# A change to a kernel

A Trainium2 kernel in Tile for eight cores. Each change is traced through the code before it is run; then its result is given, and at the end why.

## The reference

~~~python
import numpy as np
import jax
import jax.numpy as jnp
def _softmax(x, axis=-1):
    return jax.nn.softmax(x, axis=axis)
def _gelu(x):
    return jax.nn.gelu(x, approximate=True)
def _silu(x):
    return jax.nn.silu(x)
def _sigmoid(x):
    return jax.nn.sigmoid(x)
def _layernorm(x, axis=-1, eps=1e-05):
    m = jnp.mean(x, axis=axis, keepdims=True)
    v = jnp.var(x, axis=axis, keepdims=True)
    return (x - m) / jnp.sqrt(v + eps)
def _scatter_add(tgt, idx, src, axis=0):
    return tgt.at[idx].add(src)
def _segment_sum(src, seg, n):
    return jax.ops.segment_sum(src, seg, n)
kernel_name = 'mk_prb_d1_jaxref_r4_e9536c'
def setup_float32(seed: int=0):
    np.random.seed(seed)
    _w = jnp.asarray
    def _L0_attn_setup():
        import jax, jax.numpy as jnp
        import numpy as np
        D_MODEL = 256
        N_HEADS = 16
        D_HEAD = D_MODEL // N_HEADS
        B, T = (2, 512)
        EPS = 1e-05
        key = jax.random.key(0)
        ks = jax.random.split(key, 5)
        s = 1.0 / np.sqrt(D_MODEL)
        return {'x': jax.random.normal(ks[0], (B, T, D_MODEL), dtype=jnp.float32), 'W_q': jax.random.normal(ks[1], (D_MODEL, D_MODEL), dtype=jnp.float32) * s, 'W_k': jax.random.normal(ks[2], (D_MODEL, D_MODEL), dtype=jnp.float32) * s, 'W_v': jax.random.normal(ks[3], (D_MODEL, D_MODEL), dtype=jnp.float32) * s, 'W_o': jax.random.normal(ks[4], (D_MODEL, D_MODEL), dtype=jnp.float32) * s, 'gn_weight': jnp.ones((D_MODEL,), dtype=jnp.float32), 'gn_bias': jnp.zeros((D_MODEL,), dtype=jnp.float32)}
    _L0_attn_in = _L0_attn_setup()
    def _L0_ffn_setup():
        import jax, jax.numpy as jnp
        import numpy as np
        D, H, O, E, TOPK = (256, 1024, 256, 8, 2)
        B, L = (2, 512)
        ROUTE_SCALE = 1.0
        key = jax.random.key(0)
        ks = jax.random.split(key, 7)
        gb = float(np.sqrt(6.0 / (E + D)))
        return {'x': jax.random.normal(ks[0], (B, L, D), dtype=jnp.float32), 'gate_w': jax.random.uniform(ks[1], (E, D), jnp.float32, -gb, gb), 'gate_b': jnp.zeros((E,), jnp.float32), 'w1': jax.random.normal(ks[2], (E, D, H), jnp.float32) * 0.02, 'b1': jnp.zeros((E, H), jnp.float32), 'w2': jax.random.normal(ks[3], (E, H, O), jnp.float32) * 0.02, 'b2': jnp.zeros((E, O), jnp.float32)}
    _L0_ffn_in = _L0_ffn_setup()
    _d = {'L0_attn_x': _L0_attn_in['x'], 'L0_attn_W_q': _L0_attn_in['W_q'], 'L0_attn_W_k': _L0_attn_in['W_k'], 'L0_attn_W_v': _L0_attn_in['W_v'], 'L0_attn_W_o': _L0_attn_in['W_o'], 'L0_attn_gn_weight': _L0_attn_in['gn_weight'], 'L0_attn_gn_bias': _L0_attn_in['gn_bias'], 'L0_ffn_gate_w': _L0_ffn_in['gate_w'], 'L0_ffn_gate_b': _L0_ffn_in['gate_b'], 'L0_ffn_w1': _L0_ffn_in['w1'], 'L0_ffn_b1': _L0_ffn_in['b1'], 'L0_ffn_w2': _L0_ffn_in['w2'], 'L0_ffn_b2': _L0_ffn_in['b2']}
    _x0 = _d['L0_attn_x']
    _d['L0_attn_x'] = jax.random.normal(jax.random.fold_in(jax.random.key(0), 1), (4, 1024, 256), dtype=_x0.dtype)
    del _x0
    return _d
def reference_float32(L0_attn_x, L0_attn_W_q, L0_attn_W_k, L0_attn_W_v, L0_attn_W_o, L0_attn_gn_weight, L0_attn_gn_bias, L0_ffn_gate_w, L0_ffn_gate_b, L0_ffn_w1, L0_ffn_b1, L0_ffn_w2, L0_ffn_b2):
    def _L0_attn_ref(x, W_q, W_k, W_v, W_o, gn_weight, gn_bias):
        import jax, jax.numpy as jnp
        import numpy as np
        D_MODEL = 256
        N_HEADS = 16
        D_HEAD = D_MODEL // N_HEADS
        B, T = (2, 512)
        EPS = 1e-05
        b, t, dm = x.shape
        h, dh = (N_HEADS, D_HEAD)
        gammas = 1.0 - 2.0 ** (-5.0 - jnp.arange(h, dtype=jnp.float32))
        q = (x @ W_q.T).reshape(b, t, h, dh)
        k = (x @ W_k.T).reshape(b, t, h, dh)
        v = (x @ W_v.T).reshape(b, t, h, dh)
        idx = jnp.arange(t)
        diff = idx[:, None] - idx[None, :]
        pow_ = jnp.maximum(diff, 0).astype(jnp.float32)
        decay = jnp.where(diff >= 0, gammas[:, None, None] ** pow_, 0.0)
        scale = jnp.sqrt(jnp.float32(dh))
        attn = jnp.einsum('bihd,bjhd->bhij', q, k) * decay[None] / scale
        y = jnp.einsum('bhij,bjhd->bihd', attn, v)
        mean = y.mean(axis=(1, 3), keepdims=True)
        var = y.var(axis=(1, 3), keepdims=True)
        yn = (y - mean) / jnp.sqrt(var + EPS)
        yn = yn.reshape(b, t, dm) * gn_weight + gn_bias
        return yn @ W_o.T
    def _L0_ffn_ref(x, gate_w, gate_b, w1, b1, w2, b2):
        import jax, jax.numpy as jnp
        import numpy as np
        D, H, O, E, TOPK = (256, 1024, 256, 8, 2)
        B, L = (2, 512)
        ROUTE_SCALE = 1.0
        Bb, Ll, Dd = x.shape
        N = Bb * Ll
        x_flat = x.reshape(N, Dd)
        logits = x_flat @ gate_w.T + gate_b
        probs = jax.nn.softmax(logits * ROUTE_SCALE, axis=-1)
        topk_vals, topk_idx = jax.lax.top_k(probs, TOPK)
        dense_gate = jnp.zeros((N, E), probs.dtype).at[jnp.arange(N)[:, None], topk_idx].set(topk_vals)
        h = jax.nn.relu(jnp.einsum('nd,edh->neh', x_flat, w1) + b1)
        y = jnp.einsum('neh,eho->neo', h, w2) + b2
        out_flat = jnp.einsum('ne,neo->no', dense_gate, y)
        return out_flat.reshape(Bb, Ll, O)
    x = L0_attn_x
    xn = _layernorm(x, axis=-1)
    x = x + _L0_attn_ref(xn, L0_attn_W_q, L0_attn_W_k, L0_attn_W_v, L0_attn_W_o, L0_attn_gn_weight, L0_attn_gn_bias) + _L0_ffn_ref(xn, L0_ffn_gate_w, L0_ffn_gate_b, L0_ffn_w1, L0_ffn_b1, L0_ffn_w2, L0_ffn_b2)
    return x
_drawn_inputs = setup_float32
def setup_float32(seed=0):
    import zlib
    import numpy as np
    out = dict(_drawn_inputs(seed))
    spreads = {'L0_attn_gn_weight': (1.0, 0.2),
     'L0_attn_gn_bias': (0.0, 0.1),
     'L0_ffn_gate_b': (0.0, 0.721),
     'L0_ffn_b1': (0.0, 0.474),
     'L0_ffn_b2': (0.0, 0.1)}
    factors = {}
    for name, (base, spread) in spreads.items():
        noise = np.random.default_rng([zlib.crc32(name.encode()), seed]).standard_normal(out[name].shape)
        drawn = base * np.exp(spread * noise) if base else spread * noise
        out[name] = jnp.asarray(drawn.astype(out[name].dtype))
    for name, factor in factors.items():
        out[name] = (out[name] * factor).astype(out[name].dtype)
    return out
def setup_inputs():
    return {k: jnp.asarray(v).astype(jnp.bfloat16) for k, v in setup_float32(0).items()}
def reference(**inputs):
    out = reference_float32(**{k: v.astype(jnp.float32) for k, v in inputs.items()})
    return jax.tree.map(lambda v: v.astype(jnp.bfloat16), out)
~~~

## The kernel

This version passes the check below. Lines that stand in the diff are not repeated here, as marked.

~~~python
import math
from contextlib import ExitStack
import ml_dtypes
import numpy as np
from concourse import bass, mybir
from concourse.libnrt import PhysicalAddress, logical_to_physical_core_id, get_dma_mask_from_physical
BF = mybir.dt.bfloat16
F32 = mybir.dt.float32
OP = mybir.AluOpType
ACTF = mybir.ActivationFunctionType
ET = mybir.EngineType
EPS = 1e-5
NE, H = 8, 1024
def input_shard_spec():
    return {"L0_attn_x": (("core_a", "core_b"), "hbm", None)}
def _tables():
    h = np.arange(16)
    lng = np.log(1.0 - 2.0 ** (-5.0 - h.astype(np.float64)))
    p = np.arange(128)
    f = {}
    hp = np.stack([p // 16, 8 + p // 16], 1)
    f["lng"] = lng[hp]
    f["nlng"] = -lng[hp]
    tok = (np.arange(4)[None, :] * 128 + p[:, None]).astype(np.float64)
    f["dktok"] = np.exp(-tok[:, :, None] * lng[None, None, :]).reshape(128, 64)
    f["par"] = np.stack([(p // 16) % 2 == 0, (p // 16) % 2 == 1], 1).astype(np.float64)
    bd = (p[:, None] // 16 == p[None, :] // 16).astype(np.float64)
    f["bd"] = bd
    f["sid"] = (np.arange(8)[None, :] * 128 + p[:, None]).astype(np.float64)
    f["bd32"] = bd / 32.0
    f["bdg"] = np.concatenate([bd * np.exp(512 * lng[hp[:, g]])[:, None] for g in range(2)], 1)
    off, cols, n = {}, [], 0
    for k, v in f.items():
        off[k] = (n, n + v.shape[1])
        n += v.shape[1]
        cols.append(v)
    fp = np.concatenate(cols, 1).astype(np.float32)
    b = {}
# ... lines 39 to 45 stand in the diff
        n += v.shape[1]
        bcols.append(v)
    return fp, off, np.concatenate(bcols, 1).astype(ml_dtypes.bfloat16), boff
def kernel(tc, ins, outs):
    nc = tc.nc
    ctx = ExitStack()
    with ctx:
        _body(ctx, tc, nc, ins, outs[0])
def _peer(arm, r):
    k = logical_to_physical_core_id(arm.logical - arm.logical % 8 + r, arm.node_id_4)
    pa = PhysicalAddress.from_phys(k, node_id=arm.node_id_4)
    return pa, get_dma_mask_from_physical(arm.pa.phys, pa.phys)
def _body(ctx, tc, nc, ins, out):
    fp, fo, bp, bo = _tables()
    cp = ctx.enter_context(tc.sbuf_pool(name="const", bufs=1))
    wk = ctx.enter_context(tc.sbuf_pool(name="work", bufs=3))
# ... lines 62 to 68 stand in the diff
    stin = cp.tile([128, 4], F32, name="stin")
    st = cp.tile([128, 4], F32, name="st")
    gat = cp.tile([128, 4, 8, 256], BF, name="gat")
    ot = cp.tile([128, 4, 256], BF, name="ot")
    cc = ctx.enter_context(tc.collective(
        replica_groups=[list(range(8))], sems=6, shared_outs=[sin[:], stin[:], gat[:]]))
    ctx.enter_context(tc.manual_schedule(engines={ET.PE, ET.Activation, ET.DVE, ET.Pool, ET.SP}))
    fdr = nc.inline_tensor(fp, name="ftab")
    bdr = nc.inline_tensor(bp, name="btab")
    xs = cp.tile([128, 4, 256], BF, name="xs")
    xd = ins["L0_attn_x"][0].rearrange("(t p) d -> p t d", p=128)
    for i in range(2):
        nc.sync.dma_start(out=xs[:, 2 * i:2 * i + 2], in_=xd[:, 2 * i:2 * i + 2])
    cb = cp.tile([128, bp.shape[1]], BF, name="cb")
    nc.scalar.dma_start(out=cb[:], in_=bdr[:, :])
    vg = cp.tile([16, 128], BF, name="vg")
    nc.scalar.dma_start(out=vg[:], in_=ins["L0_ffn_gate_w"][:, :].rearrange("e (c p) -> (e c) p", p=128))
    wn = cp.tile([128, 4, 2, 256], BF, name="wn")
    gb = cp.tile([128, 8], BF, name="gb")
    cf = cp.tile([128, fp.shape[1]], F32, name="cf")
    def loadw(en, i):
        k = "L0_attn_W_" + "qkvo"[i]
# ... lines 91 to 99 stand in the diff
    ident = B("ident")
    vn = cp.tile([128, 128], BF, name="vn")
    nc.vector.memzero(vn[:])
    it = cp.tile([128, 512], F32, name="it")
# ... lines 104 to 109 stand in the diff
    for k, r0 in [("L0_attn_gn_weight", 96), ("L0_attn_gn_bias", 98)]:
        nc.gpsimd.dma_start(out=vn[r0:r0 + 2, :], in_=ins[k][:].rearrange("(c p) -> c p", p=128))
    nc.gpsimd.iota(iota8[:], pattern=[[1, 8]], base=0, channel_multiplier=0, allow_small_or_imprecise_dtypes=True)
    nc.gpsimd.iota(io2[:], pattern=[[2, 1024]], base=0, channel_multiplier=0, allow_small_or_imprecise_dtypes=True)
    w1 = cp.tile([128, NE, 2, H], BF, name="w1")
    w2 = cp.tile([128, NE, 8, 256], BF, name="w2")
    for e in range(NE):
        nc.sync.dma_start(out=w1[:, e], in_=ins["L0_ffn_w1"][e].rearrange("(k p) h -> p k h", p=128))
        nc.sync.dma_start(out=w2[:, e], in_=ins["L0_ffn_w2"][e].rearrange("(c p) o -> p c o", p=128))
    ones = cp.tile([128, 128], BF, name="ones")
    nc.vector.memset(ones[:], 1.0)
    eps = cp.tile([128, 1], F32, name="eps")
    nc.vector.memset(eps[:], EPS)
    M = cp.tile([128, 6, 8], BF, name="M")
    nc.vector.memzero(M[:])
    ge = cp.tile([128, 8, 9], F32, name="ge")
    nc.vector.memzero(ge[:])
    vp = cp.tile([128, 4, 8, 3, 16], BF, name="vp")
    nc.gpsimd.memzero(vp[:])
    nc.gpsimd.memzero(zsend[:])
    xg = cp.tile([128, 2, 1536], BF, name="xg")
    nc.gpsimd.memzero(xg[:, :, 1024:1536])
    yg = cp.tile([128, 2, 1536], BF, name="yg")
    nc.gpsimd.memzero(yg[:, :, 0:512])
    yes = []
    for i in range(2):
        yes.append(cp.tile([128, 2, 512], BF, name="ye%d" % i))
# ... lines 137 to 144 stand in the diff
    bs = cp.tile([128, 4, 6], F32, name="bs")
    mv = cp.tile([128, 4, 2], F32, name="mv")
    rstd = cp.tile([128, 4], F32, name="rstd")
    xn = cp.tile([128, 4, 256], BF, name="xn")
    xT = cp.tile([128, 2, 512], BF, name="xT")
    xnT = cp.tile([128, 2, 512], BF, name="xnT")
    dq = cp.tile([128, 2, 512], F32, name="dq")
    dk = cp.tile([128, 2, 512], F32, name="dk")
    wT = cp.tile([128, 4, 2, 256], BF, name="wT")
    A_, V_ = nc.scalar.copy, nc.vector.tensor_copy
    def turn(src, dst, i, cpy):
        pt = bank("ptx", "b", (128, 2, 256), BF)
        for k in range(2):
            for t in range(2):
                nc.tensor.transpose(pt[:, k, t * 128:(t + 1) * 128], src[:, 2 * i + t, k * 128:(k + 1) * 128], ident)
        cpy(out=dst[:, :, i * 256:(i + 1) * 256], in_=pt[:])
    def turnw(i, tag):
        pt = bank("pt", tag, (128, 2, 256), BF)
        for m in range(2):
            for k in range(2):
                nc.tensor.transpose(pt[:, k, m * 128:(m + 1) * 128], wn[:, i, m, k * 128:(k + 1) * 128], ident)
        A_(out=wT[:, i], in_=pt[:])
    for t in range(4):
        nc.vector.bn_stats(out=bs[:, t], in_=xs[:, t])
    for t in range(4):
        nc.vector.bn_aggr(out=mv[:, t], in_=bs[:, t])
    pvg = bank("pvg", "s0", (128, 16), BF)
    turn(xs, xT, 0, A_)
    nc.tensor.transpose(pvg[:], vg[:], ident[0:16, 0:16])
    gwT = cp.tile([128, 8, 2], BF, name="gwT")
    A_(out=gwT[:], in_=pvg[:].rearrange("p (e k) -> p e k", k=2))
    turn(xs, xT, 1, V_)
    nc.scalar.activation(out=rstd[:], in_=mv[:, :, 1], func=ACTF.Ln, bias=eps[:])
    nc.scalar.activation(out=rstd[:], in_=rstd[:], func=ACTF.Exp, scale=-0.5)
    gw = gwT[:].rearrange("p e k -> p k e")
    pl = bank("pl", "y", (128, 5, 8))
    for k in range(2):
        nc.tensor.matmul(pl[:, 4], lhsT=ones[:], rhs=gw[:, k], start=k == 0, stop=k == 1)
# ... lines 183 to 191 stand in the diff
        turn(xn, xnT, i, A_)
    def decay(g):
        nc.scalar.activation(out=dq[:, g], in_=it[:], func=ACTF.Exp, scale=F("lng")[:, g:g + 1])
        nc.scalar.activation(out=dk[:, g], in_=it[:], func=ACTF.Exp, scale=F("nlng")[:, g:g + 1])
    lg = cp.tile([128, 4, 8], F32, name="lg")
    lm = cp.tile([128, 4, 8], F32, name="lm")
    G = cp.tile([128, 8], F32, name="G")
# ... lines 199 to 206 stand in the diff
    for t in range(4):
        nc.vector.max(out=m8[:, t], in_=lg[:, t])
    for t in range(4):
        nc.vector.max_index(out=i8[:, t], in_max=m8[:, t], in_values=lg[:, t])
    i8f = cp.tile([128, 8], F32, name="i8f")
    nc.vector.tensor_tensor(out=i8f[:, 0:8:2], in0=i8[:, :, 0], in1=i8[:, :, 1], op=OP.min)
    nc.vector.tensor_tensor(out=i8f[:, 1:8:2], in0=i8[:, :, 0], in1=i8[:, :, 1], op=OP.max)
    oh = cp.tile([128, 8, 8], F32, name="oh")
    gt = cp.tile([128, 8, 8], F32, name="gt")
    io_b = iota8[:].unsqueeze(1).to_broadcast([128, 8, 8])
    i8_b = i8f[:].unsqueeze(2).to_broadcast([128, 8, 8])
    nc.vector.tensor_tensor(out=oh[:], in0=io_b, in1=i8_b, op=OP.is_equal)
    Mp = cp.tile([128, 4, 8], BF, name="Mp")
# ... lines 220 to 233 stand in the diff
    tid = cp.tile([128, 8], F32, name="tid")
    prs = cp.tile([128, 8, 10], F32, name="prs")
    gm = cp.tile([128, 8, 8], F32, name="gm")
    gs = cp.tile([128, 8], F32, name="gs")
    PT = cp.tile([128, 8, 512], BF, name="PT")
    def gates():
        nc.vector.tensor_sub(out=ex[:], in0=lg[:], in1=bc(m8[:, :, 0]))
        nc.scalar.activation(out=ex[:], in_=ex[:], func=ACTF.Exp)
        nc.vector.reduce_sum(out=sm[:], in_=ex[:], axis=mybir.AxisListType.X)
        nc.vector.reciprocal(out=sm[:], in_=sm[:])
        V_(out=rt[:, :, 0:2], in_=B("tokp").rearrange("p (t s) -> p t s", s=2))
        nc.vector.tensor_mul(out=rt[:, :, 2:10], in0=ex[:], in1=bc(sm[:]))
        nc.vector.tensor_tensor(out=ge[:, :, 0:8], in0=F("sid").unsqueeze(2).to_broadcast([128, 8, 8]),
                                in1=pps[:, 0].unsqueeze(1).to_broadcast([128, 8, 8]), op=OP.is_ge)
    def slots():
        pr = bank("pr", "y", (128, 8, 10))
        for b in range(8):
            for t in range(4):
                nc.tensor.matmul(pr[:, b], lhsT=P[:, t, b * 128:(b + 1) * 128], rhs=rt[:, t], start=t == 0, stop=t == 3,
                                 skip_group_check=True)
        V_(out=prs[:], in_=pr[:])
        nc.vector.tensor_add(out=tid[:], in0=prs[:, :, 0], in1=prs[:, :, 1])
        nc.vector.tensor_sub(out=gm[:], in0=ge[:, :, 0:8], in1=ge[:, :, 1:9])
# ... lines 257 to 263 stand in the diff
    kd = cp.tile([128, 2, 512], BF, name="kd")
    kt = cp.tile([128, 4, 256], BF, name="kt")
    def proj(i, g, name):
        pq = bank(name, "b")
        for k in range(2):
            nc.tensor.matmul(pq[:], lhsT=wT[:, i, k, g * 128:(g + 1) * 128], rhs=xnT[:, k], start=k == 0, stop=k == 1)
        return pq
    def qproj(g):
        pq = proj(0, g, "pq")
        nc.vector.scalar_tensor_tensor(out=qd[:, g], in0=pq[:], scalar=0.25, in1=dq[:, g], op0=OP.mult, op1=OP.mult)
        for par in range(2):
            (nc.gpsimd if g else nc.vector).tensor_scalar(
                out=qp[:, g, :, par], in0=qd[:, g].rearrange("p (c i) -> p c i", c=4),
                scalar1=F("par")[:, par:par + 1], scalar2=None, op0=OP.mult)
    def kproj(g):
        pk = proj(1, g, "pk")
# ... lines 280 to 286 stand in the diff
        pkv = pkvs[t]
        nc.vector.tensor_mul(out=kt[:, t].rearrange("p (h d) -> p h d", h=16),
# ... lines 289 to 296 stand in the diff
    sd = cp.tile([128, 2, 4], F32, name="sd")
    slm = cp.tile([128, 4, 2, 8], F32, name="slm")
    nc.vector.tensor_mul(out=slm[:], in0=oh[:].rearrange("p (t s) e -> p t s e", s=2),
                         in1=pps[:, 1:5].unsqueeze(2).to_broadcast([128, 4, 2, 8]))
    nc.vector.reduce_sum(out=sl[:], in_=slm[:].rearrange("p t s e -> p (t s) e"), axis=mybir.AxisListType.X)
    nc.vector.scalar_tensor_tensor(out=sd[:, 0], in0=sl[:, 0:8:2], scalar=-1.0, in1=sl[:, 1:8:2], op0=OP.mult, op1=OP.subtract)
    nc.vector.tensor_sub(out=sd[:, 1], in0=sl[:, 1:8:2], in1=sl[:, 0:8:2])
    pgs = [bank("pg%d" % i, "s%d" % i) for i in range(4)]
    P = cp.tile([128, 4, 1024], BF, name="P")
    yT = cp.tile([128, 2, 512], BF, name="yT")
    P2 = yT[:].rearrange("p a b -> p (a b)")
    ad = cp.tile([128, 3, 1024], F16, name="ad")
    regs = cp.tile([1, 8, 2], mybir.dt.int32, name="regs")
    for t in range(3):
        nc.scalar.activation(out=ad[:, t], in_=io2[:], func=ACTF.Abs, bias=sd[:, 0, t:t + 1])
    nc.vector.tensor_scalar(out=P[:, 3], in0=io2[:], scalar1=0.5, scalar2=sl[:, 6:7], op0=OP.mult, op1=OP.is_equal)
    nc.vector.tensor_scalar(out=P2, in0=io2[:], scalar1=0.5, scalar2=sl[:, 7:8], op0=OP.mult, op1=OP.is_equal)
    V_(out=regs[:, :, 0], in_=pps[0:1, 0])
    nc.vector.tensor_scalar(out=regs[:, :, 1], in0=pps[0:1, 5], scalar1=1.0, scalar2=None, op0=OP.max)
    nc.vector.tensor_add(out=P[:, 3], in0=P[:, 3], in1=P2)
    for n_, t in enumerate((3, 0, 1, 2)):
        if t < 3:
            nc.vector.tensor_scalar(out=P[:, t], in0=ad[:, t], scalar1=sd[:, 1, t:t + 1], scalar2=None, op0=OP.is_equal)
            if t:
                kvout(t - 1)
        for i in range(4):
            nc.tensor.matmul(pgs[i][:], lhsT=xn[:, t, i % 2 * 128:(i % 2 + 1) * 128],
# ... lines 324 to 341 stand in the diff
                                 rhs=vp[:, j, 4 * g:4 * g + 4, 0:3:2, :], start=j == 0, stop=j == c)
        if c < 3:
# ... lines 344 to 357 stand in the diff
        srs[e] = {}
        for et, en in engs.items():
            n = en.value_load(regs[0:1, e, 1:2], min_val=1, max_val=512)
            srs[e][et] = en.shape_register(e)
            en.move_shape([srs[e][et]], [[(1, n)]])
        if e:
            offs[e] = nc.gpsimd.value_load(regs[0:1, e, 0:1], min_val=0, max_val=1024)
            xes[e] = wk.tile([128, 2, 512], BF, name="xe", tag="xe", bufs=3)
# ... lines 366 to 419 stand in the diff
    def score(g, h):
        tl = [bank("psc%d" % r, "s%d" % r, (128, 2, 2, 128)) for r in range(4)]
        for cc_ in range(2):
            c = 2 * h + cc_
            for r in range(4):
                nc.tensor.matmul(tl[r][:, cc_], lhsT=kd[32 * r:32 * r + 32, g, c * 128:(c + 1) * 128],
                                 rhs=qp[32 * r:32 * r + 32, g, c], start=True, stop=True)
        def out_(r):
            A = wk.tile([128, 2, 2, 128], BF, name="A", tag="A%d" % r, bufs=1)
            if r % 2:
                nc.vector.tensor_mul(out=A[:].rearrange("p a b c -> p (a b) c"), in0=tl[r][:].rearrange("p a b c -> p (a b) c"),
                                     in1=B("caus").unsqueeze(1).to_broadcast([128, 4, 128]))
            else:
                A_(out=A[:], in_=tl[r][:])
                nc.gpsimd.affine_select(out=A[:].rearrange("p a b c -> p (a b) c"), in_=A[:].rearrange("p a b c -> p (a b) c"),
                                        pattern=[[0, 4], [1, 128]], compare_op=OP.is_ge, fill=0.0, base=0,
                                        channel_multiplier=-1)
            As[g, h, r] = A
        return [lambda r=r: out_(r) for r in (1, 0, 3, 2)]
    def attend(g, h):
        if h == 0:
            py = pys[g] = bank("py", "y")
            nc.tensor.matmul(py[:], lhsT=sin[:, g], rhs=qd[:, g], start=True, stop=False, skip_group_check=True)
            for c in range(1, 4):
                nc.tensor.matmul(py[:, c * 128:(c + 1) * 128], lhsT=S[:, c - 1, g], rhs=qd[:, g, c * 128:(c + 1) * 128],
                                 start=False, stop=False, skip_group_check=True)
        py = pys[g]
        for cc_ in range(2):
            c = 2 * h + cc_
            for par in range(2):
                for r in (1, 3, 0, 2):
                    nc.tensor.matmul(py[32 * r:32 * r + 32, c * 128:(c + 1) * 128],
                                     lhsT=vp[:, c, 4 * g + r].rearrange("p s d -> p (s d)")[:, par * 16:par * 16 + 32],
                                     rhs=As[g, h, r][:, cc_, par], start=False, stop=h == 1 and cc_ == 1 and par == 1, skip_group_check=True)
    def inter(g):
        py = pys[g]
        A_(out=yT[:, g], in_=py[:])
        nc.vector.bn_stats(out=ybs[:, g], in_=py[:])
        nc.vector.bn_aggr(out=ysb[:, g], in_=ybs[:, g])
        V_(out=st[:, 2 * g:2 * g + 1], in_=ysb[:, g, 0:1])
        nc.vector.scalar_tensor_tensor(out=st[:, 2 * g + 1:2 * g + 2], in0=ysb[:, g, 0:1], scalar=ysb[:, g, 0:1],
# ... lines 461 to 505 stand in the diff
        me = arm.logical % 8
# ... lines 507 to 517 stand in the diff
    b_ = cp.tile([128, 2], F32, name="b_")
    yn = cp.tile([128, 2, 512], BF, name="yn")
    nc.vector.tensor_add(out=st2[:], in0=st[:], in1=stin[:])
    pst = bank("pst", "y", (128, 4))
    nc.tensor.matmul(pst[:], lhsT=F("bd32"), rhs=st2[:], start=True, stop=True)
    V_(out=hs[:], in_=pst[:].rearrange("p (g s) -> p g s", g=2))
    nc.vector.tensor_mul(out=a_[:], in0=hs[:, :, 0], in1=hs[:, :, 0])
# ... lines 525 to 550 stand in the diff
        for j in range(2):
            for m in range(2):
                nc.tensor.transpose(pt[:, j, m * 128:(m + 1) * 128], yg[:, m, (b + j) * 128:(b + j + 1) * 128], ident)
        (A_ if b % 4 else V_)(out=ys[:, b:b + 2], in_=pt[:])
    for t in range(4):
        for b in range(8):
            nc.tensor.matmul(pos[t][:], lhsT=PT[:, b, t * 128:(t + 1) * 128], rhs=ys[:, b], start=False, stop=b == 7)
        nc.vector.tensor_add(out=ot[:, t], in0=pos[t][:], in1=xs[:, t])
    of = out[:, :, :].flatten_outer_dims().rearrange("(r t p) o -> p t r o", t=4, p=128)
    for arm in tc.SwitchCoreId([ET.Pool, ET.SP], n=128):
        me = arm.logical % 8
        if me:
            pa, mask = _peer(arm, 0)
            for t in range(4):
                cc.remote_dma(gat[:, t, me], ot[:, t], remote_sem=cc.sems[2 + t], pid=pa.pnc, routing_id=pa.rid,
                              dma_engine_mask=mask)
        else:
            for t in range(4):
                nc.sync.dma_start(out=of[:, t, 0], in_=ot[:, t])
                inc = 0
                for r in range(1, 8):
                    k = logical_to_physical_core_id(arm.logical + r, arm.node_id_4)
                    inc += bin(get_dma_mask_from_physical(k, arm.pa.phys)).count("1")
                cc.wait_inc(cc.sems[2 + t], inc, acquire=[gat[:, t]])
                nc.sync.dma_start(out=of[:, t, 1:8], in_=gat[:, t, 1:8])
~~~

## The check

Each version is built for the chip and then run in the instruction-level simulator with its race detector on. The run must end, and the outputs must be finite and agree with the reference within bounds. A version can fail by a data race, a semaphore race, a deadlock, NaN or inf, wrong values, a read of memory that it has not written, or a refusal by the build. The simulator fills memory that was never written with NaN and refuses most reads of bytes that still belong to an earlier tile. Tile gives a tile its slot at its first write; tiles of one tag take their slots in the order in which the code first writes them, while other ready work may be reordered; a deadlock over slots is found when the kernel is built.

## Change 1, to the kernel above

~~~diff
--- before.py
+++ after.py
@@ -39,7 +39,7 @@
     b["ident"] = np.eye(128)
     b["caus"] = (p[:, None] <= p[None, :]).astype(np.float64)
     b["tri"] = (p[:, None] < p[None, :]).astype(np.float64)
-    b["tokp"] = np.stack([np.stack([np.full(128, 128.0 * t), p], 1) for t in range(4)], 1).reshape(128, 8)
+    b["tokp"] = 2 * np.stack([np.stack([np.full(128, 128.0 * t), p], 1) for t in range(4)], 1).reshape(128, 8)
     boff, bcols, n = {}, [], 0
     for k, v in b.items():
         boff[k] = (n, n + v.shape[1])
@@ -62,7 +62,7 @@
     ps = ctx.enter_context(tc.psum_pool(name="ps", bufs=1))
     F16 = mybir.dt.float16
     def bank(name, tag, shape=(128, 512), dt=F32):
-        return ps.tile(list(shape), dt, name=name, tag=tag, bufs=3 if tag == "b" else 1)
+        return ps.tile(list(shape), dt, name=name, tag=tag, bufs=2 if tag == "b" else 1)
     sin = cp.tile([128, 2, 128], BF, name="sin")
     ssend = cp.tile([128, 2, 128], BF, name="ssend")
     zsend = cp.tile([128, 2, 128], BF, name="zsend")
@@ -91,9 +91,8 @@
         en.dma_start(out=wn[:, i], in_=ins[k][:, :].rearrange("(m p) d -> p m d", p=128))
     loadw(nc.sync, 1)
     loadw(nc.sync, 2)
-    nc.scalar.dma_start(out=gb[:], in_=ins["L0_ffn_gate_b"][:].unsqueeze(0).to_broadcast([128, 8]))
-    loadw(nc.scalar, 0)
     nc.scalar.preload_act_table_set("natural_log_exp_and_others")
+    loadw(nc.sync, 0)
     nc.sync.dma_start(out=cf[:], in_=fdr[:, :])
     B = lambda k: cb[:, bo[k][0]:bo[k][1]]
     F = lambda k: cf[:, fo[k][0]:fo[k][1]]
@@ -104,6 +103,7 @@
     iota8 = cp.tile([128, 8], F32, name="iota8")
     io2 = cp.tile([128, 1024], F16, name="io2")
     nc.gpsimd.iota(it[:], pattern=[[1, 512]], base=0, channel_multiplier=0, allow_small_or_imprecise_dtypes=True)
+    nc.gpsimd.dma_start(out=gb[:], in_=ins["L0_ffn_gate_b"][:].unsqueeze(0).to_broadcast([128, 8]))
     loadw(nc.gpsimd, 3)
     for k, r0, nr in [("L0_ffn_b1", 0, 64), ("L0_ffn_b2", 64, 16)]:
         nc.gpsimd.dma_start(out=vn[r0:r0 + nr, :], in_=ins[k][:, :].rearrange("e (c p) -> (e c) p", p=128))
@@ -137,8 +137,8 @@
         nc.gpsimd.memzero(yes[i][:])
     wz = cp.tile([128, 512], BF, name="wz")
     nc.vector.memzero(wz[:])
-    def warm(n):
-        pw = bank("warm", "y")
+    def warm(n, tag="y"):
+        pw = bank("warm", tag)
         for _ in range(n):
             nc.tensor.matmul(pw[:], lhsT=wz[:, 0:128], rhs=wz[:], start=True, stop=True, skip_group_check=True)
     warm(6)
@@ -183,9 +183,10 @@
     for t in range(4):
         for k in range(2):
             nc.tensor.matmul(pl[:, t], lhsT=xT[:, k, t * 128:(t + 1) * 128], rhs=gw[:, k], start=k == 0, stop=k == 1)
-    for t in range(4):
+    def norm(t):
         nc.vector.tensor_scalar(out=xn[:, t], in0=xs[:, t], scalar1=mv[:, t, 0:1], scalar2=rstd[:, t:t + 1],
                                 op0=OP.subtract, op1=OP.mult)
+    norm(0)
     turnw(1, "s1")
     turnw(2, "s2")
     for i in range(2):
@@ -199,8 +200,11 @@
     bc = lambda ap: ap.unsqueeze(2).to_broadcast([128, 4, 8])
     V_(out=G[:], in_=pl[:, 4])
     nc.vector.tensor_mul(out=lm[:], in0=G[:].unsqueeze(1).to_broadcast([128, 4, 8]), in1=bc(mv[:, :, 0]))
+    norm(1)
     nc.vector.tensor_sub(out=lg[:], in0=pl[:, 0:4], in1=lm[:])
+    norm(2)
     nc.vector.tensor_mul(out=lg[:], in0=lg[:], in1=bc(rstd[:]))
+    norm(3)
     nc.vector.tensor_add(out=lg[:], in0=lg[:], in1=gb[:].unsqueeze(1).to_broadcast([128, 4, 8]))
     m8 = cp.tile([128, 4, 8], F32, name="m8")
     i8 = cp.tile([128, 4, 8], mybir.dt.uint16, name="i8")
@@ -220,14 +224,6 @@
     nc.vector.tensor_add(out=M[:, 1:5], in0=oh[:, 0:8:2], in1=oh[:, 1:8:2])
     nc.vector.tensor_tensor(out=gt[:], in0=io_b, in1=i8_b, op=OP.is_gt)
     nc.vector.tensor_add(out=Mp[:], in0=gt[:, 0:8:2], in1=gt[:, 1:8:2])
-    pp = bank("pp", "y", (128, 6, 8))
-    nc.tensor.matmul(pp[:], lhsT=B("tri"), rhs=M[:], start=True, stop=False, skip_group_check=True)
-    for t in range(4):
-        nc.tensor.matmul(pp[:, t + 2:6], lhsT=ones[:], rhs=M[:, t + 1:t + 2].to_broadcast([128, 4 - t, 8]),
-                         start=False, stop=False, skip_group_check=True)
-    for t in range(4):
-        nc.tensor.matmul(pp[:, 0:5], lhsT=ones[:], rhs=Mp[:, t:t + 1].to_broadcast([128, 5, 8]),
-                         start=False, stop=t == 3, skip_group_check=True)
     ex = cp.tile([128, 4, 8], F32, name="ex")
     sm = cp.tile([128, 4], F32, name="sm")
     rt = cp.tile([128, 4, 10], BF, name="rt")
@@ -257,7 +253,7 @@
         nc.vector.tensor_mul(out=gm[:], in0=gm[:], in1=prs[:, :, 2:10])
         nc.vector.reduce_sum(out=gs[:], in_=gm[:], axis=mybir.AxisListType.X)
     def ptab(b):
-        nc.vector.tensor_scalar(out=PT[:, b], in0=it[:], scalar1=tid[:, b:b + 1], scalar2=gs[:, b:b + 1],
+        nc.vector.tensor_scalar(out=PT[:, b], in0=io2[:, 0:512], scalar1=tid[:, b:b + 1], scalar2=gs[:, b:b + 1],
                                 op0=OP.is_equal, op1=OP.mult)
     qd = cp.tile([128, 2, 512], BF, name="qd")
     qp = cp.tile([128, 2, 4, 2, 128], BF, name="qp")
@@ -280,7 +276,7 @@
         nc.vector.tensor_mul(out=kd[:, g], in0=pk[:], in1=dk[:, g])
     pkvs = {}
     def kvproj(t):
-        pkv = pkvs[t] = bank("pkv", "b", (128, 2, 256))
+        pkv = pkvs[t] = bank("pkv", pkv_tags.get(t, "d"), (128, 2, 256))
         for k in range(2):
             nc.tensor.matmul(pkv[:], lhsT=xnT[:, k, t * 128:(t + 1) * 128], rhs=wT[:, 1:3, k, :], start=k == 0, stop=k == 1)
     def kvout(t):
@@ -289,8 +285,22 @@
                              in0=pkv[:, 0].rearrange("p (h d) -> p h d", h=16),
                              in1=F("dktok")[:, t * 16:(t + 1) * 16].unsqueeze(2).to_broadcast([128, 16, 16]))
         A_(out=vp[:, t, :, 0:3:2, :], in_=pkv[:, 1].rearrange("p (r q d) -> p r q d", q=2, d=16))
+    pkv_tags = {0: "b", 1: "b", 2: "d"}
     for t in range(3):
         kvproj(t)
+    turnw(0, "s0")
+    turnw(3, "s1")
+    decay(0)
+    warm(2)
+    pp = bank("pp", "y", (128, 6, 8))
+    nc.tensor.matmul(pp[:], lhsT=B("tri"), rhs=M[:], start=True, stop=False, skip_group_check=True)
+    for t in range(4):
+        nc.tensor.matmul(pp[:, t + 2:6], lhsT=ones[:], rhs=M[:, t + 1:t + 2].to_broadcast([128, 4 - t, 8]),
+                         start=False, stop=False, skip_group_check=True)
+    for t in range(4):
+        nc.tensor.matmul(pp[:, 0:5], lhsT=ones[:], rhs=Mp[:, t:t + 1].to_broadcast([128, 5, 8]),
+                         start=False, stop=t == 3, skip_group_check=True)
+    warm(5, "s3")
     pps = cp.tile([128, 6, 8], F32, name="pps")
     V_(out=pps[:], in_=pp[:])
     sl = cp.tile([128, 8], F32, name="sl")
@@ -324,18 +334,13 @@
                              rhs=P[:, t, i // 2 * 512:(i // 2 + 1) * 512], start=n_ == 0, stop=n_ == 3)
     for i in range(4):
         (V_ if i % 2 else A_)(out=xg[:, i % 2, i // 2 * 512:(i // 2 + 1) * 512], in_=pgs[i][:])
-    kvproj(3)
-    kvout(2)
-    kvout(3)
     pv = bank("pv", "y", (128, 128), BF)
     nc.tensor.transpose(pv[:], vn[:], ident)
     vT = cp.tile([128, 128], F32, name="vT")
     A_(out=vT[:], in_=pv[:])
-    turnw(0, "s0")
-    turnw(3, "s1")
     S = cp.tile([128, 3, 2, 128], BF, name="S")
     def state(c):
-        pu = bank("pu", "b", (128, 2, 128))
+        pu = bank("pu", "d", (128, 2, 128))
         for g in range(2):
             for j in range(c + 1):
                 nc.tensor.matmul(pu[:, g], lhsT=kt[:, j, g * 128:(g + 1) * 128],
@@ -344,14 +349,6 @@
             nc.vector.tensor_mul(out=S[:, c], in0=pu[:], in1=F("bd").unsqueeze(1).to_broadcast([128, 2, 128]))
         else:
             nc.vector.tensor_mul(out=ssend[:], in0=pu[:], in1=F("bdg").rearrange("p (g n) -> p g n", g=2))
-    state(3)
-    decay(0)
-    for arm in tc.SwitchCoreId([ET.Pool], n=128):
-        me = arm.logical % 8
-        pa, mask = _peer(arm, me ^ 1)
-        cc.remote_dma(sin[:], (ssend if me % 2 == 0 else zsend)[:], remote_sem=cc.sems[0],
-                      pid=pa.pnc, routing_id=pa.rid, dma_engine_mask=mask)
-        cc.wait_inc(cc.sems[0], bin(mask).count("1"), acquire=[sin[:]])
     engs = {ET.PE: nc.tensor, ET.Activation: nc.scalar, ET.DVE: nc.vector}
     hTs, srs, offs, xes = {}, {}, {}, {}
     def stage(e):
@@ -366,54 +363,63 @@
             nc.gpsimd.tensor_copy(out=xes[e][:], in_=xg[:, :, bass.ds(offs[e], 512)])
         else:
             xes[e] = xg
-    def up(e, cs, extra=()):
-        extra = list(extra)
+    def unit(e, c):
         sr, xe = srs[e], xes[e]
         if e not in hTs:
             hTs[e] = wk.tile([128, 8, 512], BF, name="hT", tag="hT", bufs=2)
         hT = hTs[e]
+        ph = bank("ph", "b" if e < 6 else ("b", "b", "s0", "s1", "b", "b", "s2", "s3")[c])
+        for k in range(2):
+            nc.tensor.matmul(ph[:].shape_from_register(sr[ET.PE]), lhsT=w1[:, e, k, c * 128:(c + 1) * 128],
+                             rhs=xe[:, k, 0:512].shape_from_register(sr[ET.PE]),
+                             start=k == 0, stop=k == 1)
+        bias = vT[:, e * 8 + c:e * 8 + c + 1]
+        if c % 2 == 0:
+            s_ = sr[ET.Activation]
+            nc.scalar.activation(out=hT[:, c].shape_from_register(s_), in_=ph[:].shape_from_register(s_),
+                                 func=ACTF.Relu, bias=bias)
+        else:
+            s_ = sr[ET.DVE]
+            nc.vector.tensor_scalar(out=hT[:, c].shape_from_register(s_), in0=ph[:].shape_from_register(s_),
+                                    scalar1=bias, scalar2=0.0, op0=OP.add, op1=OP.max)
+    pyg = {}
+    def down(e, m, cs):
+        sr, hT = srs[e], hTs[e]
+        if m not in pyg:
+            pyg[m] = bank("pyg", "d" if e < 7 or m else "b")
+        py_ = pyg[m]
         for c in cs:
-            ph = bank("ph", "b")
-            for k in range(2):
-                nc.tensor.matmul(ph[:].shape_from_register(sr[ET.PE]), lhsT=w1[:, e, k, c * 128:(c + 1) * 128],
-                                 rhs=xe[:, k, 0:512].shape_from_register(sr[ET.PE]),
-                                 start=k == 0, stop=k == 1)
-            bias = vT[:, e * 8 + c:e * 8 + c + 1]
-            if c % 2 == 0:
-                s_ = sr[ET.Activation]
-                nc.scalar.activation(out=hT[:, c].shape_from_register(s_), in_=ph[:].shape_from_register(s_),
-                                     func=ACTF.Relu, bias=bias)
-            else:
-                s_ = sr[ET.DVE]
-                nc.vector.tensor_scalar(out=hT[:, c].shape_from_register(s_), in0=ph[:].shape_from_register(s_),
-                                        scalar1=bias, scalar2=0.0, op0=OP.add, op1=OP.max)
+            nc.tensor.matmul(py_[:].shape_from_register(sr[ET.PE]), lhsT=w2[:, e, c, m * 128:(m + 1) * 128],
+                             rhs=hT[:, c].shape_from_register(sr[ET.PE]), start=c == 0, stop=c == 7)
+        if 7 not in cs:
+            return
+        del pyg[m]
+        bias = vT[:, 64 + e * 2 + m:65 + e * 2 + m]
+        if e == 7:
+            off = (nc.vector if m else nc.scalar).value_load(regs[0:1, e, 0:1], min_val=0, max_val=1024)
+            dst, src = yg[:, m, bass.ds(off, 512)], py_[:]
+        else:
+            ye = yes[e % 2] if e else yg
+            s_ = sr[ET.DVE if m else ET.Activation]
+            dst, src = ye[:, m, 0:512].shape_from_register(s_), py_[:].shape_from_register(s_)
+        if m == 0:
+            nc.scalar.activation(out=dst, in_=src, func=ACTF.Identity, bias=bias)
+        else:
+            nc.vector.tensor_scalar(out=dst, in0=src, scalar1=bias, scalar2=None, op0=OP.add)
+            if e < 7:
+                put(e)
+    def both(e, extra=()):
+        extra = list(extra)
+        for c in range(8):
+            unit(e, c)
             if extra:
                 extra.pop(0)()
+            down(e - 1, c // 4, range(c % 4 * 2, c % 4 * 2 + 2))
         for f in extra:
             f()
-    def down(e):
-        sr, hT = srs[e], hTs[e]
-        ye = yes[e % 2] if e else yg
-        for m in range(2):
-            py_ = bank("pyg", "b")
-            for c in range(8):
-                nc.tensor.matmul(py_[:].shape_from_register(sr[ET.PE]), lhsT=w2[:, e, c, m * 128:(m + 1) * 128],
-                                 rhs=hT[:, c].shape_from_register(sr[ET.PE]), start=c == 0, stop=c == 7)
-            bias = vT[:, 64 + e * 2 + m:65 + e * 2 + m]
-            if m == 0:
-                s_ = sr[ET.Activation]
-                nc.scalar.activation(out=ye[:, m, 0:512].shape_from_register(s_), in_=py_[:].shape_from_register(s_),
-                                     func=ACTF.Identity, bias=bias)
-            else:
-                s_ = sr[ET.DVE]
-                nc.vector.tensor_scalar(out=ye[:, m, 0:512].shape_from_register(s_), in0=py_[:].shape_from_register(s_),
-                                        scalar1=bias, scalar2=None, op0=OP.add)
     def put(e):
         if e:
             nc.gpsimd.tensor_copy(out=yg[:, :, bass.ds(offs[e], 512)], in_=yes[e % 2][:])
-    def put_last(e):
-        off = nc.vector.value_load(regs[0:1, e, 0:1], min_val=0, max_val=1024)
-        V_(out=yg[:, :, bass.ds(off, 512)], in_=yes[e % 2][:])
     ysb = cp.tile([128, 2, 2], F32, name="ysb")
     ybs = cp.tile([128, 2, 6], F32, name="ybs")
     pys, As = {}, {}
@@ -461,45 +467,43 @@
                                        in1=ysb[:, g, 1:2], op0=OP.mult, op1=OP.add)
     stage(0)
     stage(1)
-    up(0, range(0, 4))
-    qproj(0)
-    up(0, range(4, 8))
-    kproj(0)
+    for c in range(8):
+        unit(0, c)
+        if c == 1:
+            kvout(2)
+            kvproj(3)
+        if c == 3:
+            kvout(3)
     stage(2)
-    down(0)
+    state(3)
+    for arm in tc.SwitchCoreId([ET.Pool], n=128):
+        me = arm.logical % 8
+        pa, mask = _peer(arm, me ^ 1)
+        cc.remote_dma(sin[:], (ssend if me % 2 == 0 else zsend)[:], remote_sem=cc.sems[0],
+                      pid=pa.pnc, routing_id=pa.rid, dma_engine_mask=mask)
+        cc.wait_inc(cc.sems[0], bin(mask).count("1"), acquire=[sin[:]])
+    both(1, [lambda: qproj(0), lambda: kproj(0), gates])
+    slots()
     for c in range(3):
         state(c)
+    stage(3)
+    ev = score(0, 0)
     decay(1)
-    gates()
-    slots()
-    ev = score(0, 0)
-    up(1, range(0, 8), ev)
-    stage(3)
-    down(1)
-    put(1)
+    both(2, ev + [lambda: qproj(1), lambda: kproj(1)])
+    stage(4)
     attend(0, 0)
     ev = score(0, 1)
-    up(2, range(0, 4), ev)
-    qproj(1)
-    up(2, range(4, 8))
-    kproj(1)
-    stage(4)
-    down(2)
-    put(2)
+    both(3, ev)
+    stage(5)
     attend(0, 1)
     inter(0)
     ev = score(1, 0)
-    up(3, range(0, 8), ev)
-    stage(5)
-    down(3)
-    put(3)
+    both(4, ev + [lambda b=b: ptab(b) for b in (0, 1)])
+    stage(6)
     attend(1, 0)
     ev = score(1, 1)
-    up(4, range(8), ev)
-    stage(6)
-    ptab(0)
-    down(4)
-    put(4)
+    both(5, ev + [lambda b=b: ptab(b) for b in (2, 3)])
+    stage(7)
     attend(1, 1)
     inter(1)
     for arm in tc.SwitchCoreId([ET.Pool], n=128):
@@ -507,11 +511,11 @@
         pa, mask = _peer(arm, me ^ 1)
         cc.remote_dma(stin[:], st[:], remote_sem=cc.sems[1], pid=pa.pnc, routing_id=pa.rid, dma_engine_mask=mask)
         cc.wait_inc(cc.sems[1], bin(mask).count("1"), acquire=[stin[:]])
-    up(5, range(8), [lambda b=b: ptab(b) for b in (1, 2, 3)])
-    stage(7)
-    down(5)
-    put(5)
-    ptab(4)
+    both(6, [lambda b=b: ptab(b) for b in (4, 5, 6, 7)])
+    for c in range(5):
+        unit(7, c)
+        if c < 4:
+            down(6, 0, range(c * 2, c * 2 + 2))
     st2 = cp.tile([128, 4], F32, name="st2")
     hs = cp.tile([128, 2, 2], F32, name="hs")
     a_ = cp.tile([128, 2], F32, name="a_")
@@ -525,26 +529,22 @@
     nc.vector.tensor_sub(out=a_[:], in0=hs[:, :, 1], in1=a_[:])
     nc.scalar.activation(out=a_[:], in_=a_[:], func=ACTF.Ln, bias=eps[:])
     nc.scalar.activation(out=a_[:], in_=a_[:], func=ACTF.Exp, scale=-0.5)
-    up(6, range(4))
+    for c in range(5, 8):
+        unit(7, c)
+        down(6, 1, range(c * 2 - 10, c * 2 - 8))
+    down(6, 1, range(6, 8))
     nc.vector.tensor_mul(out=a_[:], in0=a_[:], in1=vT[:, 96:98])
     nc.vector.tensor_mul(out=b_[:], in0=hs[:, :, 0], in1=a_[:])
     nc.vector.tensor_sub(out=b_[:], in0=vT[:, 98:100], in1=b_[:])
     for g in range(2):
         nc.vector.tensor_scalar(out=yn[:, g], in0=yT[:, g], scalar1=a_[:, g:g + 1], scalar2=b_[:, g:g + 1],
                                 op0=OP.mult, op1=OP.add)
-    up(6, range(4, 8))
-    down(6)
-    put(6)
-    ptab(5)
-    ptab(6)
-    ptab(7)
     pos = [bank("pfin%d" % t, "s%d" % t, (128, 256)) for t in range(4)]
     for t in range(4):
         for g in range(2):
             nc.tensor.matmul(pos[t][:], lhsT=yn[:, g, t * 128:(t + 1) * 128], rhs=wT[:, 3, g], start=g == 0, stop=False)
-    up(7, range(8))
-    down(7)
-    put_last(7)
+    for m in range(2):
+        down(7, m, range(8))
     ys = cp.tile([128, 8, 256], BF, name="ys")
     for b in range(0, 8, 2):
         pt = bank("pty", "b", (128, 2, 256), BF)
~~~

### Trace

1. The diff in order.
 - `tokp` is doubled.
 - Tag "b" goes from 3 PSUM slots to 2; tag "d" is new.
 - `gb` moves to the Pool queue; `loadw(..., 0)` moves to SP.
 - `warm` takes a tag.
 - `xn` is normalised by `norm(t)`: `norm(0)` in the old place, `norm(1)`, `norm(2)`, `norm(3)` among the logit instructions.
 - `pp`, `turnw(0)`, `turnw(3)` and `decay(0)` move near `kvproj`.
 - `ptab` reads `io2[:, 0:512]`.
 - `kvproj` and `state` use "d".
 - `state(3)` and the `sin` exchange move after expert 0's units.
 - `up`/`down` become `unit`/`down`/`both`, with `pyg` in "d" (the last m = 0 in "b").
 - Expert 7 writes `yg` straight from PSUM.
 - The tail is interleaved again.

2. Do the doubled table and `ptab` agree? `tokp` holds 256t and 2p, at most 768 and 254, exact in bf16. Their sum `tid` is twice the token. `io2` is an iota of step 2, so its first 512 entries are 0 to 1022, exact in fp16. Token 511 gives 1022 on both sides. This closes.

3. Does PSUM fit? "b" takes 2, "d" 1, "y" 1 and s0 to s3 take 4. That is 8 banks, the number the Trainium skill's PSUM page gives.

4. Does every read of `xn` follow its write? The old loop `for t in range(4):` wrote all four blocks before `turnw(1, "s1")`. The new text in order is:
 - `norm(0)`
 - `turnw(1, "s1")`, `turnw(2, "s2")`
 - `for i in range(2):` with body `turn(xn, xnT, i, A_)`
 - `def decay(g)`, then `lg`, `lm`, `G`
 - `V_(out=G[:], ...)`, the `lm` multiplication, `norm(1)`, the subtraction, `norm(2)`, the multiplication, `norm(3)`.

 The loop is at the body's top level, not inside a deferred function: its header is the hunk's last context line, and the `turn` call is the next line of the kernel.

5. Run that loop. In `turn`, the source is `src[:, 2 * i + t, k * 128:(k + 1) * 128]`.
 - i = 0, k = 0, t = 0 reads `xn[:, 0, 0:128]`, written by `norm(0)`.
 - i = 0, k = 0, t = 1 reads `xn[:, 1, 0:128]`; `norm(1)` comes later in the code.
 - i = 1 reads `xn[:, 2]` and `xn[:, 3]`, whose writers also come later.

 Could Tile still place `norm(1)` first? Dependencies follow the order of the accesses as the code makes them, so the transpose is an earlier reader and `norm(1)` is a write that waits for it. `manual_schedule` also names PE and DVE. Nothing orders the write before the read.

6. Does another instruction fill `xn[:, 1:4]` earlier? The tile is made by `cp.tile([128, 4, 256], BF, name="xn")` under its own name in a one-buffer pool. Printed writers are only the `norm` calls. The memzeros go to `vn`, `M`, `ge`, `vp`, `zsend`, parts of `xg` and `yg`, `yes` and `wz`. So 3 of 4 blocks are unwritten when PE reads them. The simulator's fill there is NaN, and these transposes feed `xnT`, then `kvproj`, `qproj` and `kproj`. The finding is a read of never-written SBUF on every schedule.

7. The slots of "b" and "d". `pkv` 0 and 1 take the two "b" slots, and `kvout(0)` and `kvout(1)` free them inside the P loop before `unit(0, 0)`. `pkv` 2 holds "d" until `kvout(2)` after c = 1; `kvproj(3)` follows, `kvout(3)` follows c = 3, then `state(3)`. In `both(1)`, `pyg` m = 0 holds "d" for c = 0 to 3 and is evacuated at c = 3; m = 1 follows for c = 4 to 7. `state(0..2)` come after. No cycle appears.

8. `hT` has 2 slots. `both(e)` fills hT(e) while `down(e - 1)` reads hT(e - 1); hT(e - 2) had its last reader in the preceding `both`. At the end, hT(7) starts after `both(6)` has finished `down(5)`. `xe` has 3 slots: stage(4) reuses the slot of xe(1), whose readers were in `both(1)`. Both close.

9. The exchange: each core issues its `remote_dma` to `sin` before `wait_inc`, and `ssend` comes from `state(3)` above it. `attend(0, 0)` reads `sin` later. The send does not depend on the wait, so there is no cycle between cores.

10. Expert 7: `py_` receives columns through `shape_from_register(sr[ET.PE])`, whose length is loaded from `regs[0:1, e, 1:2]`, a token count of that expert. The evacuation is `src = yg[:, m, bass.ds(off, 512)], py_[:]` in effect: all 512 columns of the bank. With 1024 slots over eight experts, the mean count is 128, so columns from n to 511 were not written under this tile's name and hold what an earlier user of the bank left ("b" had `ph`, "d" had `pyg`). The old code read only n columns into the zeroed `yes`. Would the values matter? The tail lands at `yg` columns at or above 1024, while the transposes read up to `(b + j + 1) * 128` = 1024, so not numerically. The read itself is still of an earlier tile's bytes. This is a second fault of the same kind, met far later.

11. The tail's tags: for e ≥ 6, c = 2, 3, 6, 7 use s0, s1, s2, s3. `score(1, 1)` is evacuated in `both(5)` before expert 6, and `pos` takes the s banks after unit(7, 7). `down(6, 1)` covers 0-1, 2-3, 4-5, then 6-7. Complete.

12. Ranking: step 5 is certain and comes earliest, at the second transpose of `turn(xn, xnT, 0, A_)`. Step 10 would come only at the end. The read of unwritten memory should be reported first; NaN in an output is the same fault seen later. The forecast is a failed check on a read of memory never written.

Verdict before the run: it reads memory that it has not written, or goes out of bounds (chance of passing: 3 in 100).

### Result

The version produced NaN or inf.

~~~text
concourse.bass_interp.WorkerFailure: Worker process crashed during simulation: 1 (exit code 1), 2 (exit code 1), 3 (exit code 1), 4 (exit code 1), 5 (exit code 1), 6 (exit code 1), 7 (exit code 1), 8 (exit code 1)
Worker 1 raised bass_rust.NonfiniteError: ptx_249 has 32768 nan elements, 50%
(The other workers' errors are in this exception's `raised`, and on stderr.)
~~~

## Trying a fix

Step 5 found it: `ptx_249` holds 128 x 512 elements, and its two t = 1 blocks are 32768, the 50% of NaN. The loop must follow `norm(3)`. Step 10's partly filled bank is mended too, by zeroing expert 7's `pyg` before its matmuls.

~~~diff
--- before.py
+++ after.py
@@ -190,6 +190,4 @@
     turnw(1, "s1")
     turnw(2, "s2")
-    for i in range(2):
-        turn(xn, xnT, i, A_)
     def decay(g):
         nc.scalar.activation(out=dq[:, g], in_=it[:], func=ACTF.Exp, scale=F("lng")[:, g:g + 1])
@@ -206,4 +204,6 @@
     nc.vector.tensor_mul(out=lg[:], in0=lg[:], in1=bc(rstd[:]))
     norm(3)
+    for i in range(2):
+        turn(xn, xnT, i, A_)
     nc.vector.tensor_add(out=lg[:], in0=lg[:], in1=gb[:].unsqueeze(1).to_broadcast([128, 4, 8]))
     m8 = cp.tile([128, 4, 8], F32, name="m8")
@@ -388,4 +388,6 @@
         if m not in pyg:
             pyg[m] = bank("pyg", "d" if e < 7 or m else "b")
+            if e == 7:
+                nc.vector.memset(pyg[m][:], 0.0)
         py_ = pyg[m]
         for c in cs:
~~~

All four `xn` blocks are now written before either `turn`, and the order on PE and Activation is unchanged. Expert 7's whole bank is written under its own tile before the wide read; `start` clears bits, not data, so the zeros past n stay. The banks remain eight. The new risks are the simulator's view of zeroed columns after `start`, and a further fault that the early NaN hid. Chance of passing: 77 in 100.

The patched version passed the check.

The run confirms the repair of `xn`, with the patched version not run on a chip. It cures that fault: every block is written before its transposes. The `memset` of expert 7's banks was not tested alone, so neither its need nor its effect is proven.

## Why change 1 failed

The deciding rule comes from the code: a block must be written above its reader, because Tile orders accesses as the code makes them and a later write waits for the read. The NaN comes from the simulator's fill. In the passing kernel the full loop over `xn` stood above the transposes.

On a chip the transposes would take leftover SBUF bytes into `xnT`, so the projections would be wrong: harm follows from the code (not run).

The trace in hindsight. Step 5 decided it, and step 6 added that nothing else printed writes the block, though some lines are left out. The share of NaN settles that the first `turn` failed: the second reads blocks 2 and 3, both unwritten, and would give 100%.

Step 12 is false in "The read of unwritten memory should be reported first": the message reports NaN in the transposes' own PSUM tile. Step 1 is too broad in saying that `kvproj` uses "d": `pkv_tags` keeps `kvproj(0)` and `kvproj(1)` on "b", as step 7 has it. The line that step 10 quotes begins `dst, src =` in the code, with `yg` as the destination.

Step 10's second fault, `py_[:]` read whole after a shorter write, was not reached by the failing run. The patched version fills the bank first, so its pass does not show whether the check would have refused that read. By step 10's own count the extra columns are not read from `yg` later. The pass agrees with steps 7 to 9 and 11, which found no cycle and no missing part.

To carry over. When a loop that fills a tile is split into calls spread down the code, list each reader with the block it indexes and check that the writer of that block stands above it.
